# A change to a kernel

A Trainium2 kernel in raw Bass. Each change is traced through the code before it is run; then its result is given, and at the end why.

## The inputs

From the reference program:

~~~python
kernel_name = 'mk_gps_d2_gnn_r8_2fac3e'
~~~

The reference program's inputs, by name, type and shape:

~~~text
x: float32 [6250, 256]
src: int32 [106250]
dst: int32 [106250]
L0_gnn_W_left: float32 [512, 256]
L0_gnn_b_left: float32 [256]
L0_gnn_W_right: float32 [256, 256]
L0_mix_w_qkv: float32 [1536, 256]
L0_mix_w_out: float32 [256, 512]
L0_mix_b_out: float32 [256]
L0_ffn_Wr: float32 [256, 8]
L0_ffn_br: float32 [8]
L0_ffn_W1: float32 [8, 256, 256]
L0_ffn_b1: float32 [8, 256]
L0_ffn_g1: float32 [8, 256]
L0_ffn_be1: float32 [8, 256]
L0_ffn_m1: float32 [8, 256]
L0_ffn_v1: float32 [8, 256]
L0_ffn_W2: float32 [8, 256, 256]
L0_ffn_b2: float32 [8, 256]
L0_ffn_g2: float32 [8, 256]
L0_ffn_be2: float32 [8, 256]
L0_ffn_m2: float32 [8, 256]
L0_ffn_v2: float32 [8, 256]
L0_ffn_Wo: float32 [8, 256, 256]
L0_ffn_bo: float32 [8, 256]
L1_gnn_W: float32 [256, 256]
L1_gnn_b: float32 [256]
L1_gnn_mag_w: float32 [1, 256]
L1_gnn_mag_b: float32 [1]
L1_gnn_attn_w: float32 [1, 512]
L1_mix_W_qkv: float32 [256, 384]
L1_mix_W_out: float32 [128, 256]
L1_mix_b_out: float32 [256]
L1_ffn_router_w: float32 [8, 256]
L1_ffn_w1: float32 [8, 256, 256]
L1_ffn_b1: float32 [8, 256]
L1_ffn_w2: float32 [8, 256, 256]
L1_ffn_b2: float32 [8, 256]
~~~

## The kernel

This version passes the check below. Parts that the changes do not touch are left out, as marked.

~~~python
from contextlib import ExitStack
import concourse.bass as bass
from concourse import mybir
F32 = mybir.dt.float32
F16 = mybir.dt.float16
I32 = mybir.dt.int32
ALU = mybir.AluOpType
ACT = mybir.ActivationFunctionType
AX = mybir.AxisListType.X
P = 128
N = 6250
E = 106250
D = 256
KD = D // P
T = 125
NT = N // T
PAIRS = NT // 2
TP = 2 * T
CH = 18
WIN = CH * P
# ... lines 21 to 26 left out
HD0 = 64
# ... lines 28 to 32 left out
LN_EPS = 1e-5
# ... lines 34 to 36 left out
def col(ap, n):
    return ap.unsqueeze(2).to_broadcast([ap.shape[0], ap.shape[1], n])
def mid(ap, n):
    return ap.unsqueeze(1).to_broadcast([ap.shape[0], n, ap.shape[1]])
ROOT_STEPS = 11
def inverse_root(dve, step, y, x, t):
    step(dve.tensor_scalar(t.bitcast(I32), x.bitcast(I32), 1, None, ALU.logical_shift_right))
    step(dve.tensor_scalar(y.bitcast(I32), t.bitcast(I32), -1.0, float(0x5F3759DF), ALU.mult, ALU.add))
    for _ in range(3):
        step(dve.tensor_tensor(t, y, y, ALU.mult))
        step(dve.scalar_tensor_tensor(t, t, -0.5, x, ALU.mult, ALU.mult))
        step(dve.scalar_tensor_tensor(y, t, 1.5, y, ALU.add, ALU.mult))
def gps_kernel(nc, a, out):
    ctx = ExitStack()
    with ctx:
        def sb(name, shape, dt=F32):
            return ctx.enter_context(nc.sbuf_tensor(name, shape, dt))
        def sem(name):
            return ctx.enter_context(nc.semaphore(name))
# ... lines 56 to 60 left out
        xtab = nc.dram_tensor("xtab", (N, 2 * D), F16).ap()
        xnT_d = nc.dram_tensor("xnT_d", (P, KD, N), F32).ap()
# ... lines 63 to 72 left out
        kT_all = sb("kT_all", [P, N])
        v_all = sb("v_all", [T, NT, HID1])
        ring = sb("ring", [P, 2, CH, ROW1])
# ... lines 76 to 79 left out
        srcw = sb("srcw", [P, NT * CH], I32)
        relw = sb("relw", [P, NT * CH])
        idx = sb("idx", [P, 2, CH], I32)
        ident = sb("ident", [P, P])
        ones = sb("ones", [P, P])
        ones16 = sb("ones16", [P, 1], F16)
        zeros = sb("zeros", [P, 512])
        iota = sb("iota", [P, T])
        thr = sb("thr", [P, NT])
# ... lines 89 to 108 left out
        flag = sb("flag", [1, 1], I32)
        ht_all = sb("ht_all", [T, NT])
        iota8 = sb("iota8", [T, EX])
        fl = sb("fl", [P, 4])
        lay = sb("lay", [P, 512])
        nothing = sb("nothing", [1, 96])
        xin = sb("xin", [T, 2, D])
        xT = sb("xT", [P, KD, TP])
        base = sb("base", [T, 2, D])
        st = sb("st", [T, 2, 6])
        mv = sb("mv", [T, 2, 2])
        rs = sb("rs", [T, 2])
        nb = sb("nb", [T, 2])
# ... lines 122 to 129 left out
        sm = sb("sm", [T, 24, 2])
# ... lines 131 to 133 left out
        ps = [ctx.enter_context(nc.psum_tensor(f"ps{i}", [P, 512], F32)) for i in range(8)]
# ... lines 135 to 139 left out
        wkvT = f2[:, 2048:2048 + 2 * KV0].rearrange("p (k d) -> p k d", k=KD)
# ... lines 141 to 145 left out
        load_experts0 = sem("load_experts0")
        load_experts1 = sem("load_experts1")
# ... lines 148 to 153 left out
        asum = kT_all[:, 648:649]
        bfull = kT_all[:, 656:656 + 2 * T].rearrange("p (t n) -> p t n", t=2)
        magb = kT_all[0:T, 910:911]
        wright = kT_all[:, 1024:1024 + 2 * D].rearrange("p (k d) -> p k d", k=KD)
        wmean = kT_all[:, 1600:1632]
        bnt = kT_all[:, 1664:1664 + 64].rearrange("p (l v n) -> p l v n", l=2, v=2)
        dst_all = v_all[:, :, :].rearrange("p t d -> p (t d)")[:, 0:850].bitcast(I32)
        dstf = v_all[:, :, :].rearrange("p t d -> p (t d)")[:, 900:985]
# ... lines 162 to 170 stand in the diff
        for k in range(KD):
            for g in range(2):
                turns.append((wkvT[:, k, 512 * g:512 * g + 512],
                              [(wqkv0[:, 4 + 4 * g + r, k * P:k * P + P], P) for r in range(4)]))
# ... lines 175 to 187 left out
        def carry(engine):
# ... lines 189 to 191 left out
            if engine.engine == nc.gpsimd.engine:
                return engine.tensor_tensor(target, nothing[0:1, 0:1], nothing[0:1, 1:2], ALU.add)
            return engine.memset(target, 0.0)
# ... lines 195 to 200 stand in the diff
        turned_copied = sem("turned_copied")
        s_dve = sem("setup_dve")
        s_count = sem("setup_counted")
# ... lines 204 to 206 left out
        s_match = sem("setup_matches")
        windows = sem("windows_loaded")
        nslow_zero = sem("nslow_zero")
        with nc.Block() as block:
            @block.sync
            def _(sp):
# ... lines 213 to 242 left out
                sp.dma_start(Wo[:, :, :, :], a["L0_ffn_Wo"].rearrange("e (k p) d -> p e k d", p=P)).then_inc(load_experts0, 16)
                sp.wait_ge(zeroed, 1)
                for k in range(PAIRS):
# ... lines 246 to 257 stand in the diff
                pool.memset(ident[:, :], 0.0).then_inc(made, 1)
                pool.memset(ones[:, :], 1.0).then_inc(made, 1)
                pool.memset(nothing[:, 0:2], 0.0).then_inc(made, 1)
                pool.memset(ones16[:, :], 1.0).then_inc(made, 1)
                pool.memset(hrow[:, :, D:D + 1], 1.0).then_inc(made, 1)
                pool.iota(idx[:, 0, 0:1], pattern=[[0, 1]], base=0, channel_multiplier=0).then_inc(made, 1)
                pool.iota(kT_all[:, 2000:2000 + T].bitcast(I32), pattern=[[1, T]], base=0, channel_multiplier=0).then_inc(made, 1)
                pool.iota(kT_all[:, 2200:2200 + NT].bitcast(I32), pattern=[[T, NT]], base=0, channel_multiplier=0).then_inc(made, 1)
                pool.wait_ge(made, 8)
# ... lines 267 to 269 left out
            def _(dve):
                n = [0]
                def step(ins):
                    n[0] += 1
                    ins.then_inc(s_dve, 1)
                    dve.wait_ge(s_dve, n[0])
# ... lines 276 to 311 left out
                step(dve.tensor_reduce(asum, asq, AX, ALU.add))
                dve.tensor_copy(bfull, col(bcol, T)).then_inc(s_count, 1)
# ... lines 314 to 316 left out
                step(dve.tensor_copy(c3[:, 0:1], magb))
                step(dve.tensor_copy(asum, ps[5][:, 16:17]))
                inverse_root(dve, step, hbound[:, :], asum, asq[:, 0:1])
# ... lines 320 to 338 stand in the diff
                pe.wait_ge(s_count, 1)
                pe.matmul(ps[4][0:1, 0:NT], ones[0:T, 0:1], cnt, start=True, stop=True).then_inc(s_norm, 1)
                pe.wait_ge(load_setup, 16 * setup_loads[0])
# ... lines 342 to 349 left out
                pe.wait_ge(s_count, 2)
                for k in range(KD):
                    for o in range(2):
                        pe.matmul(ps[5][:, 2 * k:2 * k + 2], gnnW[:, o, k * P:k * P + P], acol[:, :, o],
                                  start=(o == 0), stop=(o == 1))
# ... lines 355 to 367 stand in the diff
        xTp = [xT[:, :, 0:T], xT[:, :, T:TP]]
        a_load = [sem("a_x_loaded_0"), sem("a_x_loaded_1")]
        a_norm = sem("a_stats_mean")
        a_root = sem("a_root_steps")
        a_nb = sem("a_shift")
# ... lines 373 to 382 stand in the diff
        a_ms = sem("a_mean_squares")
        a_r = sem("a_kv_var_product")
        a_v = sem("a_v_scaled")
        a_dots = sem("a_dots")
# ... lines 387 to 430 stand in the diff
                    for u in range(2):
                        t = i * 2 + u
                        pool.wait_ge(a_hi, t + 1)
                        pool.tensor_tensor(x16[:, u, D:2 * D], xn[:, u, :], x16[:, u, 0:D], ALU.subtract)\
# ... lines 435 to 517 stand in the diff
            def _(dve):
                dve.memset(dsb, 0.0).then_inc(f_copied, 1)
                dve.wait_ge(f_copied, 1)
                for h in range(2):
                    r = slice(HD0 * h, HD0 * h + HD0)
                    dve.tensor_scalar(dsb[r, :, r], ps[6][r, :].rearrange("p (q d) -> p q d", q=4)[:, :, r],
                                      1.0 / N, None, ALU.mult).then_inc(f_copied, 1)
                dve.wait_ge(f_product, 1)
                for g in range(2):
                    dve.tensor_copy(gsb[:, 2 * g:2 * g + 2, :].rearrange("p q d -> p (q d)"), ps[g][:, :])\
                        .then_inc(f_copied, 1)
# ... lines 529 to 534 stand in the diff
                for q in range(4):
                    last = pe.matmul(ps[q // 2][:, (q % 2) * D:(q % 2) * D + D], dsb[:, q, :], woutT[:, q, :],
                                     start=True, stop=True)
                last.then_inc(f_product, 1)
                pe.wait_ge(f_copied, 5)
                for k in range(KD):
                    for q in range(4):
# ... lines 542 to 547 stand in the diff
                for w, name in ((W1, "L0_ffn_W1"), (W2, "L0_ffn_W2")):
                    sp.dma_start(w[:, :, :, :], a[name].rearrange("e (k p) d -> p e k d", p=P))\
                        .then_inc(load_experts0, 16)
# ... lines 551 to 567 left out
        with nc.Block() as block:
# ... lines 569 to 596 left out
            def _(dve):
                with flagged(dve):
                    with dve.Fori(0, NT) as t:
                        done = [0]
                        def step(ins, before=t * G_TILE):
                            done[0] += 1
                            ins.then_inc(g_dve, 1)
                            dve.wait_ge(g_dve, before + done[0])
# ... lines 605 to 706 left out
        tmpp = zeros[0:T, :].rearrange("p (u d) -> p u d", u=2)
        smp = sb("smp", [T, 8, 2])
        stp = sb("stp", [T, 2, 6])
        mvp = sb("mvp", [T, 2, 2])
        wE = sb("wE", [T, 2, EX])
# ... lines 712 to 756 stand in the diff
                def load_front(i):
                    wait(sp, made, 1)
                    wait(sp, b_hn, 2 * i)
                    sp.dma_start(base[:, :, :], pair_rows(nslow_d, i)).then_inc(b_base, 16)
                    wait(sp, made, 1)
                    wait(sp, b_xb, i)
                    sp.dma_start(xin[:, :, :], pair_rows(a["x"], i)).then_inc(b_x, 16)
                    wait(sp, made, 1)
                    wait(sp, b_lin, i)
                    sp.dma_start(xT[:, :, :], xnT_d[:, :, bass.ds(i * TP, TP)]).then_inc(b_xT, 16)
# ... lines 767 to 778 left out
                def body(j, front, post, ahead):
                    if post:
                        store_x2(j - 1)
                    if ahead:
                        load_front(j + 2)
                    if post:
                        store_h(j - 1)
# ... lines 786 to 794 left out
            def _(pool):
                def gather(i):
                    for u in range(2):
                        t = i * 2 + u
                        wait(pool, b_seg, t - 1)
                        wait(pool, b_rows[u], 16 * CH * i)
                        pool.tensor_copy(idx[:, u, :], srcw[:, bass.ds(t * CH, CH)]).then_inc(b_idx, 1)
                        wait_apart(pool, b_idx, t + 1)
                        for c in range(CH):
                            pool.indirect_dma_start(
                                ring16[:, u, c, 0:2 * D], None, xtab,
                                bass.IndirectOffsetOnAxis(ap=idx[:, u, c:c + 1], axis=0)).then_inc(b_rows[u], 16)
                gather(0)
                with pool.Fori(1, PAIRS) as i:
# ... lines 809 to 815 stand in the diff
                            last = pe.matmul(ps[bank][:, m * D:m * D + TP], w[:, e, k, m * P:m * P + P],
                                             rhs[:, k, :], start=(k == 0), stop=(k == KD - 1))
                    last.then_inc(done, 1)
                def segment_sums(i):
                    for u in range(2):
                        t = i * 2 + u
                        wait(pe, b_rows[u], 16 * CH * (i + 1))
# ... lines 823 to 837 left out
                def linear(i):
                    wait(pe, b_xT, 16 * (i + 1))
                    wait(pe, b_hnT, i + 1)
                    for u in range(2):
                        for k in range(2 * KD):
                            src = xT if k < KD else hnT
# ... lines 844 to 872 left out
                def keys_values(p):
                    wait(pe, b_x2T, p + 1)
                    for k in range(KD):
                        pe.matmul(ps[6][:, 0:TP], wqkv1[:, k, HID1:2 * HID1], x2T[:, k, :],
                                  start=(k == 0), stop=(k == KD - 1))
                    for u in range(2):
                        for k in range(KD):
                            pe.matmul(ps[6][0:T, TP + u * HID1:TP + u * HID1 + HID1],
                                      x2T[:, k, u * T:u * T + T], wqkv1[:, k, 2 * HID1:3 * HID1],
                                      start=(k == 0), stop=(k == KD - 1))
                    for u in range(2):
                        for k in range(KD):
                            last = pe.matmul(ps[6][0:T, KV_EXT + 3 * u:KV_EXT + 3 * u + 3],
                                             x2T[:, k, u * T:u * T + T], wg3[:, k, :],
                                             start=(k == 0), stop=(k == KD - 1))
                    last.then_inc(b_kv, 1)
# ... lines 889 to 899 left out
                def body(j, front, post, ahead):
                    fronts = {0: segment_sums, 2: turn_mean, 3: linear, 5: turn_x1, 6: logits, 7: turn_weights,
                              8: expert_biases}
                    posts = {1: turn_x2, 2: keys_values, 4: raw_h}
                    def slot(s):
                        if post and s in posts:
                            posts[s](j - 1)
                        if front and s in fronts:
                            fronts[s](j + 1)
                    wait(pe, b_in, j + 1)
                    wait(pe, b_h1, 2 * EX * j)
                    hidden(W1, uT, 0, 2, b_A)
                    slot(0)
                    for e in range(EX):
                        n = EX * j + e
                        if e + 1 < EX:
                            wait(pe, b_h1, 2 * n + 2)
                            hidden(W1, uT, e + 1, 2, b_A)
                        wait(pe, b_h1, 2 * n + 2)
                        wait(pe, b_h2, 2 * n)
                        hidden(W2, h1, e, 3, b_B)
                        if e:
                            out_of(j, e - 1)
                        slot(e + 1)
                    out_of(j, EX - 1)
                def out_of(j, e):
# ... lines 926 to 928 left out
                    for u in range(2):
                        for k in range(KD):
                            last = pe.matmul(ps[4 + e % 2][0:T, u * D:u * D + D], h2[:, k, u * T:u * T + T],
# ... lines 932 to 937 stand in the diff
            @block.scalar
            def _(act):
                def copy_mean(i):
                    wait(act, b_hnTp, i + 1)
                    act.copy(hnT[:, :, :], turned_pair(7)).then_inc(b_hnT, 1)
                def normalize_x1(i):
                    wait(act, b_nb, i + 1)
                    for u in range(2):
                        act.activation(xn[:, u, :], xf[:, u, :], ACT.Identity, bias=nb[:, u:u + 1],
                                       scale=rs[:, u:u + 1]).then_inc(b_u, 1)
# ... lines 948 to 986 left out
                def body(j, front, post, ahead):
                    fronts = {2: copy_mean, 4: normalize_x1, 5: copy_x1, 8: copy_weights}
                    posts = {0: normalize_x2, 1: copy_x2, 2: copy_keys_values, 3: magnitude_exp}
                    def slot(s):
                        if post and s in posts:
                            posts[s](j - 1)
                        if front and s in fronts:
                            fronts[s](j + 1)
                    relu(j, 0, 2, 0, h1, b_A, b_B, EX * j, b_h1)
                    slot(0)
                    for e in range(EX):
                        n = EX * j + e
                        if e + 1 < EX:
                            relu(j, e + 1, 2, 0, h1, b_A, b_B, n + 1, b_h1)
                            if e + 1 == EX - 1 and front:
                                router_exp(j + 1)
                                hand_on(j + 1)
                        elif front:
                            copy_weights(j + 1)
                        relu(j, e, 3, 1, h2, b_B, b_Y, n, b_h2)
                        if e + 1 < EX:
                            slot(e + 1)
# ... lines 1009 to 1020 left out
            def _(dve):
# ... lines 1022 to 1104 left out
                def squares(p):
                    wait(dve, b_hr, p + 1)
                    wait(dve, b_h, 3 * p)
                    dve.tensor_tensor(tmpp[:, :, :], bank2(6), mid(gb[:, :], 2), ALU.add).then_inc(b_hb, 1)
                    wait(dve, b_hb, p + 1)
                    wait(dve, b_x2Tp, p + 1)
                    for u in range(2):
                        dve.tensor_tensor_reduce(xnp[:, u, :], tmpp[:, u, :], tmpp[:, u, :], 1.0, 0.0, ALU.mult,
                                                 ALU.add, smp[:, 1, u:u + 1]).then_inc(b_ss, 1)
                def scaled_h(p):
                    wait(dve, b_ss, 2 * p + 2)
                    steps = [0]
                    def step(ins):
                        steps[0] += 1
                        ins.then_inc(b_normp, 1)
                        dve.wait_ge(b_normp, POST_STEPS * p + NORM_STEPS + steps[0])
# ... lines 1121 to 1234 left out
        with nc.Block() as block:
# ... lines 1236 to 1278 left out
            def _(pe):
# ... lines 1280 to 1284 left out
                with pe.Fori(0, PAIRS) as i:
# ... lines 1286 to 1291 left out
                    for u in range(2):
                        pe.matmul(ps[1][:, 0:HID1], ekT[:, u, :], v_all[:, bass.ds(i * 2 + u, 1), :],
                                  start=False, stop=False, skip_group_check=True)
                        last = pe.matmul(ps[2][:, 0:1], ekT[:, u, :], ones[0:T, 0:1], start=False, stop=False,
                                         skip_group_check=True)
# ... lines 1297 to 1323 left out
        with nc.Block() as block:
# ... lines 1325 to 1368 left out
            def _(dve):
                with flagged(dve):
                    with dve.Fori(0, NT) as t:
                        done = [0]
                        def step(ins, before=t * I_TILE):
                            done[0] += 1
                            ins.then_inc(i_dve, 1)
                            dve.wait_ge(i_dve, before + done[0])
# ... lines 1377 to 1450 left out
        with nc.Block() as block:
            @block.sync
            def _(sp):
# ... lines 1454 to 1463 left out
                def store(p):
                    wait(sp, made, 1)
                    wait(sp, c_acc, 2 * EX * (p + 1))
                    sp.dma_start(pair_rows(out, p), x4).then_inc(c_out, 16)
                def body(j, front, post, ahead):
                    if post:
                        store(j - 1)
                    if ahead:
                        load_front(j + 2)
# ... lines 1473 to 1478 left out
            def _(pool):
                def gather(i):
                    for u in range(2):
                        t = i * 2 + u
                        wait(pool, c_agg, t - 1)
                        wait(pool, c_rows[u], 16 * CH * i)
                        pool.tensor_copy(idx[:, u, :], srcw[:, bass.ds(t * CH, CH)]).then_inc(c_idx, 1)
                        wait_apart(pool, c_idx, t + 1)
                        for c in range(CH):
                            pool.indirect_dma_start(
                                ring[:, u, c, :], None, htab,
                                bass.IndirectOffsetOnAxis(ap=idx[:, u, c:c + 1], axis=0)).then_inc(c_rows[u], 16)
                gather(0)
                with pool.Fori(1, PAIRS) as i:
# ... lines 1493 to 1499 stand in the diff
                    wait(pe, c_E, CH * t)
                    pe.transpose(ps[3][0:T, 0:P], vm[:, u, :], ident[:, :]).then_inc(c_vT, 1)
                def shift_row(i, u):
                    wait(pe, c_dg, 2 * i + u + 1)
                    pe.matmul(ps[3][:, P:P + T], ones[0:T, :], dg[:, u, :], start=True, stop=True).then_inc(c_row, 1)
# ... lines 1505 to 1542 left out
                def hidden(j, e):
                    wait(pe, c_g, 2 * (EX * j + e) - 2)
                    bank = 2 if e % 2 == 0 else 6
# ... lines 1546 to 1550 left out
                def body(j, front, post, ahead):
# ... lines 1552 to 1556 left out
                    for e in range(EX):
                        n = EX * j + e
                        src = h1 if e % 2 == 0 else h2
# ... lines 1560 to 1595 left out
                    stage(0)
                for u in range(2):
                    turn_max(1, u)
# ... lines 1599 to 1604 stand in the diff
                def edge_exp(i, u):
                    t = 2 * i + u
                    wait(act, c_row, t + 1)
                    wait(act, c_vm, t + 1)
                    for c in range(CH):
                        act.activation(big[:, u, c, :], ps[3][:, P:P + T], ACT.Exp,
                                       bias=ring[:, u, c, D + 1:D + 2]).then_inc(c_E, 1)
# ... lines 1612 to 1634 left out
                def gelu(j, e):
# ... lines 1636 to 1638 left out
                    bank = 2 if e % 2 == 0 else 6
# ... lines 1640 to 1643 left out
                def body(j, front, post, ahead):
                    for e in range(5):
                        gelu(j, e)
                    if ahead:
                        edge_exp(j + 2, 0)
                    if front:
                        tanh(j + 1)
                    gelu(j, 5)
                    if front:
                        normalize_x3(j + 1)
                    gelu(j, 6)
                    if front:
                        copy_x3(j + 1)
                    gelu(j, 7)
                    if front:
                        router_exp(j + 1)
                        hand_on(j + 1)
                        copy_weights(j + 1)
                    if ahead:
                        edge_exp(j + 2, 1)
# ... lines 1664 to 1671 left out
            def _(dve):
                def steps(semaphore, before):
                    done = [0]
                    def step(ins):
                        done[0] += 1
                        ins.then_inc(semaphore, 1)
                        dve.wait_ge(semaphore, before + done[0])
# ... lines 1679 to 1698 left out
                def shift(i, u):
# ... lines 1700 to 1887 left out
~~~

## The check

Each version is built for the chip and then run in the instruction-level simulator with its race detector on. The run must end, and the outputs must be finite and agree with the reference within bounds. A version can fail by a data race, a semaphore race, a deadlock, NaN or inf, wrong values, a read of memory that it has not written, or a refusal by the build. The simulator fills memory that was never written with NaN and refuses most reads of bytes that still belong to an earlier tile.

## Change 1, to the kernel above

~~~diff
--- before.py
+++ after.py
@@ -162,9 +162,9 @@
         cnt = v_all[:, :, :].rearrange("p t d -> p (t d)")[:, 1000:1050]
         startf = v_all[:, :, :].rearrange("p t d -> p (t d)")[0:1, 1100:1150]
         starti = v_all[:, :, :].rearrange("p t d -> p (t d)")[0:1, 1200:1250].bitcast(I32)
-        dstw = ring[:, 0, :, :].rearrange("p c d -> p (c d)")[:, 0:NT * CH].bitcast(I32)
-        ge = ring[:, 0, :, :].rearrange("p c d -> p (c d)")[:, 1000:1000 + NT * CH]
-        lt = ring[:, 0, :, :].rearrange("p c d -> p (c d)")[:, 2000:2000 + NT * CH]
+        dstw = kT_all[:, 4500:4500 + NT * CH].bitcast(I32)
+        ge = kT_all[:, 1600:1600 + NT * CH]
+        lt = kT_all[:, 2600:2600 + NT * CH]
         cmp = ring[0:T, :, :, :].rearrange("p u c d -> p (u c d)")[:, 0:NT * 85]\
             .rearrange("p (t s) -> p t s", t=NT)
         turns = []
@@ -195,6 +195,45 @@
         def wait_apart(engine, semaphore, value):
             engine.wait_ge(semaphore, value)
             return carry(engine)
+        def wait(engine, semaphore, value):
+            if not isinstance(value, int) or value > 0:
+                engine.wait_ge(semaphore, value)
+        def bank2(n):
+            return ps[n][0:T, :].rearrange("p (u d) -> p u d", u=2)
+        def turned_pair(n):
+            return ps[n][:, 0:KD * TP].rearrange("p (k n) -> p k n", k=KD)
+        def transpose_pair(pe, bank, src):
+            for u in range(2):
+                for k in range(KD):
+                    last = pe.transpose(ps[bank][:, k * TP + u * T:k * TP + u * T + T],
+                                        src[:, u, k * P:k * P + P], ident[0:T, 0:T])
+            return last
+        NORM_STEPS = 5 + ROOT_STEPS
+        def norm(dve, x, s, m, v, w, y, shift, counted, n, free, done):
+            for u in range(2):
+                dve.bn_stats(s[:, u, :], x[:, u, :]).then_inc(counted, 1)
+            wait_apart(dve, counted, n + 2)
+            for u in range(2):
+                dve.bn_aggr(m[:, u, :], s[:, u, :]).then_inc(counted, 1)
+            dve.wait_ge(counted, n + 4)
+            if free is not None:
+                wait(dve, *free)
+            dve.tensor_scalar(v, m[:, :, 1], LN_EPS, None, ALU.add).then_inc(counted, 1)
+            dve.wait_ge(counted, n + 5)
+            steps = [0]
+            def step(ins):
+                steps[0] += 1
+                ins.then_inc(counted, 1)
+                dve.wait_ge(counted, n + 5 + steps[0])
+            inverse_root(dve, step, y, v, w)
+            dve.scalar_tensor_tensor(shift, m[:, :, 0], -1.0, y, ALU.mult, ALU.mult).then_inc(done, 1)
+        LAST = PAIRS - 1
+        def pipeline(engine, body):
+            body(0, True, False, True)
+            with engine.Fori(1, LAST - 1) as j:
+                body(j, True, True, True)
+            body(LAST - 1, True, True, False)
+            body(LAST, False, True, False)
         made = sem("made")
         zeroed = sem("zeroed")
         turned = sem("turned")
@@ -246,12 +285,6 @@
                     sp.dma_start(nslow_d[k * TP:k * TP + TP, :].rearrange("(u p) d -> p u d", u=2), zeros[0:T, :].rearrange("p (u d) -> p u d", u=2))\
                         .then_inc(nslow_zero, 16)
                 sp.wait_ge(s_start, 1)
-                with sp.Fori(0, NT) as t:
-                    start = sp.value_load(starti[0:1, bass.ds(t, 1)], min_val=0, max_val=E - WIN)
-                    sp.dma_start(srcw[:, bass.ds(t * CH, CH)],
-                                 a["src"][bass.ds(start, WIN)].rearrange("(p c) -> p c", p=P)).then_inc(windows, 16)
-                    sp.dma_start(dstw[:, bass.ds(t * CH, CH)],
-                                 a["dst"][bass.ds(start, WIN)].rearrange("(p c) -> p c", p=P)).then_inc(windows, 16)
                 sp.wait_ge(nslow_zero, 16 * PAIRS)
             @block.gpsimd
             def _(pool):
@@ -320,19 +353,6 @@
                 step(dve.tensor_tensor(hbound[:, :], hbound[:, :], asum, ALU.mult))
                 step(dve.tensor_scalar(hbound[:, :], hbound[:, :], 1.51, 1.0, ALU.mult, ALU.add))
                 step(dve.tensor_scalar(nbound[:, :], hbound[:, :], -1.0, None, ALU.mult))
-                dve.wait_ge(windows, 32 * NT)
-                step(dve.tensor_copy(relw[:, :], dstw))
-                rel3 = relw[:, :].rearrange("p (t c) -> p t c", t=NT)
-                step(dve.tensor_tensor(rel3, rel3, col(thr[:, :], CH), ALU.subtract))
-                step(dve.tensor_scalar(ge, relw[:, :], 0.0, None, ALU.is_ge))
-                step(dve.tensor_scalar(lt, relw[:, :], float(T), None, ALU.is_lt))
-                step(dve.tensor_tensor(ge, ge, lt, ALU.mult))
-                dve.tensor_reduce(fl[:, 0:1], ge, AX, ALU.add).then_inc(s_count, 1)
-                dve.wait_ge(s_match, 1)
-                step(dve.tensor_scalar(fl[:, 1:2], ps[6][:, 0:1], float(E), None, ALU.not_equal))
-                step(dve.tensor_scalar(fl[:, 2:3], fl[:, 1:2], -1.0, 1.0, ALU.mult, ALU.add))
-                step(dve.tensor_scalar(relw[:, :], relw[:, :], fl[:, 2:3], fl[:, 1:2], ALU.mult, ALU.subtract))
-                step(dve.tensor_copy(flag[:, :], fl[0:1, 1:2]))
             @block.tensor
             def _(pe):
                 pe.wait_ge(made, 9)
@@ -355,13 +375,12 @@
                 for o in range(2):
                     pe.matmul(ps[5][0:T, 8:10], bfull[:, o, :], acol[:, :, o], start=(o == 0), stop=(o == 1))
                 pe.matmul(ps[5][:, 16:17], ones[:, :], asum, start=True, stop=True).then_inc(s_a, 1)
-                pe.wait_ge(s_count, 3)
-                pe.matmul(ps[6][:, 0:1], ones[:, :], fl[:, 0:1], start=True, stop=True).then_inc(s_match, 1)
         sq = big[0:T, :, :, :].rearrange("p u c d -> p u (c d)")[:, :, 0:KV0]
         kc = ring[0:T, 0, :, :].rearrange("p c d -> p (c d)")[:, 0:1024].rearrange("p (u d) -> p u d", u=2)
         vc = ring[0:T, 0, :, :].rearrange("p c d -> p (c d)")[:, 1024:2048].rearrange("p (u d) -> p u d", u=2)
         x16 = ring[0:T, 1, :, :].rearrange("p c d -> p (c d)")[:, 0:512].bitcast(F16)\
             .rearrange("p (u d) -> p u d", u=2)
+        vr = v_all[:, :, :].rearrange("p t d -> p (t d)")[:, 2048:3072].rearrange("p (u d) -> p u d", u=2)
         rk = ring[0:T, 1, :, :].rearrange("p c d -> p (c d)")[:, 600:640].rearrange("p (u d) -> p u d", u=2)
         rk8, rk8y, rk8t = (ring[0:T, 1, :, :].rearrange("p c d -> p (c d)")[:, n:n + 16]
                            .rearrange("p (u d) -> p u d", u=2) for n in (700, 716, 732))
@@ -373,10 +392,10 @@
         a_xn = sem("a_xn")
         a_hi = sem("a_hi")
         a_lo = sem("a_lo")
-        a_tab = sem("a_table_stored")
+        a_tab = [sem("a_table_stored_0"), sem("a_table_stored_1")]
         a_tr = sem("a_turned")
         a_xT = sem("a_xT")
-        a_xTs = sem("a_xT_stored")
+        a_xTs = [sem("a_xT_stored_0"), sem("a_xT_stored_1")]
         a_kv = sem("a_kv")
         a_k = sem("a_k_copied")
         a_sq = sem("a_squares")
@@ -387,44 +406,75 @@
         with nc.Block() as block:
             @block.sync
             def _(sp):
-                with sp.Fori(0, PAIRS) as i:
+                def load(i):
+                    for u in range(2):
+                        wait(sp, made, 1)
+                        wait(sp, a_xn, 2 * i - 1 + u)
+                        sp.dma_start(xin[:, u, :], a["x"][bass.ds((2 * i + u) * T, T), :]).then_inc(a_load[u], 16)
+                def window(t):
+                    start = sp.value_load(starti[0:1, bass.ds(t, 1)], min_val=0, max_val=E - WIN)
+                    sp.dma_start(srcw[:, bass.ds(t * CH, CH)],
+                                 a["src"][bass.ds(start, WIN)].rearrange("(p c) -> p c", p=P)).then_inc(windows, 16)
+                    sp.dma_start(dstw[:, bass.ds(t * CH, CH)],
+                                 a["dst"][bass.ds(start, WIN)].rearrange("(p c) -> p c", p=P)).then_inc(windows, 16)
+                def store(i):
                     for u in range(2):
                         t = i * 2 + u
-                        sp.wait_ge(made, 1)
-                        sp.wait_ge(a_xn, t - u)
-                        sp.dma_start(xin[:, u, :], a["x"][bass.ds(t * T, T), :]).then_inc(a_load[u], 16)
-                    for u in range(2):
-                        t = i * 2 + u
-                        sp.wait_ge(made, 1)
-                        sp.wait_ge(a_lo, t + 1)
-                        sp.wait_ge(a_hi, t + 1)
-                        sp.dma_start(xtab[bass.ds(t * T, T), :], x16[:, u, :]).then_inc(a_tab, 16)
-                        sp.wait_ge(made, 1)
-                        sp.wait_ge(a_xT, t + 1)
-                        sp.dma_start(xnT_d[:, :, bass.ds(t * T, T)], xTp[u]).then_inc(a_xTs, 16)
-                sp.wait_ge(a_tab, 16 * NT)
-                sp.wait_ge(a_xTs, 16 * NT)
+                        wait(sp, made, 1)
+                        wait(sp, a_lo, t + 1)
+                        wait(sp, a_hi, t + 1)
+                        sp.dma_start(xtab[bass.ds(t * T, T), :], x16[:, u, :]).then_inc(a_tab[u], 16)
+                        wait(sp, made, 1)
+                        wait(sp, a_xT, t + 1)
+                        sp.dma_start(xnT_d[:, :, bass.ds(t * T, T)], xTp[u]).then_inc(a_xTs[u], 16)
+                def body(i):
+                    load(i + 1)
+                    window(2 * i)
+                    window(2 * i + 1)
+                    store(i)
+                load(0)
+                body(0)
+                with sp.Fori(1, LAST) as i:
+                    body(i)
+                window(2 * LAST)
+                window(2 * LAST + 1)
+                store(LAST)
+                for u in range(2):
+                    sp.wait_ge(a_tab[u], 16 * PAIRS)
+                    sp.wait_ge(a_xTs[u], 16 * PAIRS)
             @block.scalar
             def _(act):
-                with act.Fori(0, PAIRS) as i:
+                def normalize(i):
                     for u in range(2):
                         t = i * 2 + u
-                        act.wait_ge(a_nb, i + 1)
-                        act.wait_ge(a_lo, t - u)
-                        act.wait_ge(a_tr, t - u)
+                        wait(act, a_nb, i + 1)
+                        wait(act, a_lo, t - 1)
+                        wait(act, a_tr, t - 1)
                         act.activation(xn[:, u, :], xin[:, u, :], ACT.Identity, bias=nb[:, u:u + 1],
                                        scale=rs[:, u:u + 1]).then_inc(a_xn, 1)
-                        act.wait_ge(a_tab, 16 * (t - u))
-                        act.wait_ge(a_xn, t + 1)
+                        wait(act, a_tab[u], 16 * i)
+                        wait(act, a_xn, t + 1)
                         act.copy(x16[:, u, 0:D], xn[:, u, :]).then_inc(a_hi, 1)
-                    for u in range(2):
-                        t = i * 2 + u
-                        act.wait_ge(a_kv, t + 1)
-                        act.wait_ge(a_ms, t - u)
-                        act.activation(sq[:, u, 0:512], ps[2 * u][0:T, :], ACT.Square).then_inc(a_sq, 1)
-                        act.activation(sq[:, u, 512:1024], ps[2 * u + 1][0:T, :], ACT.Square).then_inc(a_sq, 1)
-                        act.wait_ge(a_dots, t - u)
-                        act.copy(kc[:, u, :], ps[2 * u][0:T, :]).then_inc(a_k, 1)
+                def squares(i, u):
+                    t = i * 2 + u
+                    wait(act, a_kv, t + 1)
+                    wait(act, a_ms, t - 1)
+                    act.activation(sq[:, u, 0:512], ps[2 * u][0:T, :], ACT.Square).then_inc(a_sq, 1)
+                    act.activation(sq[:, u, 512:1024], ps[2 * u + 1][0:T, :], ACT.Square).then_inc(a_sq, 1)
+                    wait(act, a_dots, t - 1)
+                    act.copy(kc[:, u, :], ps[2 * u][0:T, :]).then_inc(a_k, 1)
+                    wait(act, a_v, t - 1)
+                    act.copy(vr[:, u, :], ps[2 * u + 1][0:T, :]).then_inc(a_k, 1)
+                def body(i):
+                    squares(i, 0)
+                    normalize(i + 1)
+                    squares(i, 1)
+                normalize(0)
+                body(0)
+                with act.Fori(1, LAST) as i:
+                    body(i)
+                squares(LAST, 0)
+                squares(LAST, 1)
             @block.gpsimd
             def _(pool):
                 with pool.Fori(0, PAIRS) as i:
@@ -435,83 +485,101 @@
                             .then_inc(a_lo, 1)
             @block.vector
             def _(dve):
-                with dve.Fori(0, PAIRS) as i:
+                def moments(i):
+                    for u in range(2):
+                        wait(dve, a_load[u], 16 * (i + 1))
+                    norm(dve, xin, st, mv, sm[:, 14, :], sm[:, 15, :], rs[:, :], nb[:, :], a_norm, NORM_STEPS * i,
+                         (a_xn, 2 * i), a_nb)
+                def copy_turned(i):
+                    for u in range(2):
+                        t = i * 2 + u
+                        wait(dve, a_tr, t + 1)
+                        wait(dve, a_xTs[u], 16 * i)
+                        wait(dve, a_kv, t - 1)
+                        dve.tensor_copy(xTp[u], ps[4 + u][:, 0:2 * T].rearrange("p (k n) -> p k n", k=KD))\
+                            .then_inc(a_xT, 1)
+                def scale_values(i):
+                    for u in range(2):
+                        wait(dve, a_sq, 4 * i + 2 * u + 2)
+                        dve.tensor_reduce(rk[:, u, 0:16], sq[:, u, :].rearrange("p (h d) -> p h d", d=HD0),
+                                          AX, ALU.add).then_inc(a_ms, 1)
+                    wait(dve, a_ms, 2 * i + 2)
+                    dve.tensor_scalar(rk[:, :, 0:16], rk[:, :, 0:16], 1.0 / HD0, LN_EPS, ALU.mult, ALU.add)\
+                        .then_inc(a_r, 1)
+                    wait(dve, a_r, 2 * i + 1)
+                    dve.tensor_tensor(rk8, rk[:, :, 0:8], rk[:, :, 8:16], ALU.mult).then_inc(a_r, 1)
+                    wait(dve, a_r, 2 * i + 2)
                     done = [0]
                     def step(ins):
                         done[0] += 1
                         ins.then_inc(a_root, 1)
-                        dve.wait_ge(a_root, (2 * ROOT_STEPS + 1) * i + done[0])
-                    for u in range(2):
-                        dve.wait_ge(a_load[u], 16 * (i + 1))
-                        dve.bn_stats(st[:, u, :], xin[:, u, :]).then_inc(a_norm, 1)
-                    wait_apart(dve, a_norm, 4 * i + 2)
-                    for u in range(2):
-                        dve.bn_aggr(mv[:, u, :], st[:, u, :]).then_inc(a_norm, 1)
-                    dve.wait_ge(a_norm, 4 * i + 4)
-                    dve.wait_ge(a_xn, 2 * i)
-                    step(dve.tensor_scalar(sm[:, 14, :], mv[:, :, 1], LN_EPS, None, ALU.add))
-                    inverse_root(dve, step, rs[:, :], sm[:, 14, :], sm[:, 15, :])
-                    dve.scalar_tensor_tensor(nb[:, :], mv[:, :, 0], -1.0, rs[:, :], ALU.mult, ALU.mult)\
-                        .then_inc(a_nb, 1)
-                    for u in range(2):
-                        t = i * 2 + u
-                        dve.wait_ge(a_tr, t + 1)
-                        dve.wait_ge(a_xTs, 16 * (t - u))
-                        dve.wait_ge(a_kv, t - u)
-                        dve.tensor_copy(xTp[u], ps[4 + u][:, 0:2 * T].rearrange("p (k n) -> p k n", k=KD))\
-                            .then_inc(a_xT, 1)
-                    for u in range(2):
-                        dve.wait_ge(a_sq, 4 * i + 2 * u + 2)
-                        dve.tensor_reduce(rk[:, u, 0:16], sq[:, u, :].rearrange("p (h d) -> p h d", d=HD0),
-                                          AX, ALU.add).then_inc(a_ms, 1)
-                    dve.wait_ge(a_ms, 2 * i + 2)
-                    dve.tensor_scalar(rk[:, :, 0:16], rk[:, :, 0:16], 1.0 / HD0, LN_EPS, ALU.mult, ALU.add)\
-                        .then_inc(a_r, 1)
-                    dve.wait_ge(a_r, 2 * i + 1)
-                    dve.tensor_tensor(rk8, rk[:, :, 0:8], rk[:, :, 8:16], ALU.mult).then_inc(a_r, 1)
-                    dve.wait_ge(a_r, 2 * i + 2)
+                        dve.wait_ge(a_root, ROOT_STEPS * i + done[0])
                     inverse_root(dve, step, rk8y, rk8, rk8t)
-                    dve.wait_ge(a_dots, 2 * i)
-                    for u in range(2):
+                    wait(dve, a_dots, 2 * i)
+                    for u in range(2):
+                        wait(dve, a_k, 4 * i + 2 * u + 2)
                         dve.tensor_tensor(vc[:, u, :].rearrange("p (h d) -> p h d", d=HD0),
-                                          ps[2 * u + 1][0:T, :].rearrange("p (h d) -> p h d", d=HD0),
+                                          vr[:, u, :].rearrange("p (h d) -> p h d", d=HD0),
                                           col(rk8y[:, u, :], HD0), ALU.mult).then_inc(a_v, 1)
+                def body(i):
+                    moments(i + 1)
+                    scale_values(i)
+                    copy_turned(i + 1)
+                moments(0)
+                copy_turned(0)
+                body(0)
+                with dve.Fori(1, LAST) as i:
+                    body(i)
+                scale_values(LAST)
             @block.tensor
             def _(pe):
-                pe.matmul(ps[6][:, :], zeros[:, 0:P], zeros[:, :], start=True, stop=False,
-                          skip_group_check=True)
-                with pe.Fori(0, PAIRS) as i:
+                def turn(i):
                     for u in range(2):
                         t = i * 2 + u
-                        pe.wait_ge(a_xn, t + 1)
-                        pe.wait_ge(a_xT, t - u)
+                        wait(pe, a_xn, t + 1)
+                        wait(pe, a_xT, t - 1)
                         for k in range(KD):
                             last = pe.transpose(ps[4 + u][:, k * T:k * T + T], xn[:, u, k * P:k * P + P],
                                                 ident[0:T, 0:T])
                         last.then_inc(a_tr, 1)
+                def keys_values(i):
                     for u in range(2):
                         t = i * 2 + u
-                        pe.wait_ge(a_xT, t + 1)
-                        pe.wait_ge(a_k, t - u)
-                        pe.wait_ge(a_v, t - u)
+                        wait(pe, a_xT, t + 1)
+                        wait(pe, a_k, 2 * (t - 1))
                         for half in range(2):
                             for k in range(KD):
                                 last = pe.matmul(ps[2 * u + half][0:T, :], xTp[u][:, k, :],
                                                  wkvT[:, k, 512 * half:512 * half + 512],
                                                  start=(k == 0), stop=(k == KD - 1))
                         last.then_inc(a_kv, 1)
+                def dots(i):
                     for u in range(2):
                         t = i * 2 + u
-                        pe.wait_ge(a_k, t + 1)
-                        pe.wait_ge(a_v, t + 1)
+                        wait(pe, a_k, 2 * t + 2)
+                        wait(pe, a_v, t + 1)
                         for q in range(4):
                             last = pe.matmul(ps[6][:, q * P:q * P + P], vc[:, u, q * P:q * P + P],
                                              kc[:, u, q * P:q * P + P], start=False, stop=False,
                                              skip_group_check=True)
                         last.then_inc(a_dots, 1)
-        dsb = ring[:, 0, :, :].rearrange("p c d -> p (c d)")[:, 0:512].rearrange("p (q d) -> p q d", q=4)
-        gsb = ring[:, 0, :, :].rearrange("p c d -> p (c d)")[:, 512:1536].rearrange("p (q d) -> p q d", q=4)
+                pe.matmul(ps[6][:, :], zeros[:, 0:P], zeros[:, :], start=True, stop=False,
+                          skip_group_check=True)
+                turn(0)
+                keys_values(0)
+                turn(1)
+                with pe.Fori(1, LAST) as i:
+                    keys_values(i)
+                    turn(i + 1)
+                    dots(i - 1)
+                keys_values(LAST)
+                dots(LAST - 1)
+                dots(LAST)
+        dsb = kT_all[:, 0:512].rearrange("p (q d) -> p q d", q=4)
+        gsb = kT_all[:, 512:1536].rearrange("p (q d) -> p q d", q=4)
         f_copied = sem("f_copied")
+        f_steps = sem("f_window_steps")
+        f_found = sem("f_edges_counted")
         f_product = sem("f_product")
         with nc.Block() as block:
             @block.vector
@@ -529,6 +597,24 @@
                 dve.wait_ge(f_product, 2)
                 dve.tensor_tensor(WL[:, 0:KD, :], WL[:, 0:KD, :], ps[2][:, :].rearrange("p (k d) -> p k d", k=KD),
                                   ALU.add).then_inc(f_copied, 1)
+                n = [0]
+                def f_step(ins):
+                    n[0] += 1
+                    ins.then_inc(f_steps, 1)
+                    dve.wait_ge(f_steps, n[0])
+                dve.wait_ge(windows, 32 * NT)
+                f_step(dve.tensor_copy(relw[:, :], dstw))
+                rel3 = relw[:, :].rearrange("p (t c) -> p t c", t=NT)
+                f_step(dve.tensor_tensor(rel3, rel3, col(thr[:, :], CH), ALU.subtract))
+                f_step(dve.tensor_scalar(ge, relw[:, :], 0.0, None, ALU.is_ge))
+                f_step(dve.tensor_scalar(lt, relw[:, :], float(T), None, ALU.is_lt))
+                f_step(dve.tensor_tensor(ge, ge, lt, ALU.mult))
+                dve.tensor_reduce(fl[:, 0:1], ge, AX, ALU.add).then_inc(f_found, 1)
+                dve.wait_ge(s_match, 1)
+                f_step(dve.tensor_scalar(fl[:, 1:2], ps[7][:, 0:1], float(E), None, ALU.not_equal))
+                f_step(dve.tensor_scalar(fl[:, 2:3], fl[:, 1:2], -1.0, 1.0, ALU.mult, ALU.add))
+                f_step(dve.tensor_scalar(relw[:, :], relw[:, :], fl[:, 2:3], fl[:, 1:2], ALU.mult, ALU.subtract))
+                f_step(dve.tensor_copy(flag[:, :], fl[0:1, 1:2]))
             @block.tensor
             def _(pe):
                 pe.wait_ge(f_copied, 3)
@@ -542,6 +628,8 @@
                         last = pe.matmul(ps[2][:, k * D:k * D + D], wqkv0[:, q, k * P:k * P + P], gsb[:, q, :],
                                          start=(q == 0), stop=(q == 3))
                 last.then_inc(f_product, 1)
+                pe.wait_ge(f_found, 1)
+                pe.matmul(ps[7][:, 0:1], ones[:, :], fl[:, 0:1], start=True, stop=True).then_inc(s_match, 1)
             @block.sync
             def _(sp):
                 sp.wait_ge(f_product, 2)
@@ -712,45 +800,6 @@
         ext = sb("ext", [T, 2, 3])
         KV_EXT = TP + 2 * HID1
         CNT = 504
-        def wait(engine, semaphore, value):
-            if not isinstance(value, int) or value > 0:
-                engine.wait_ge(semaphore, value)
-        def bank2(n):
-            return ps[n][0:T, :].rearrange("p (u d) -> p u d", u=2)
-        def turned_pair(n):
-            return ps[n][:, 0:KD * TP].rearrange("p (k n) -> p k n", k=KD)
-        def transpose_pair(pe, bank, src):
-            for u in range(2):
-                for k in range(KD):
-                    last = pe.transpose(ps[bank][:, k * TP + u * T:k * TP + u * T + T],
-                                        src[:, u, k * P:k * P + P], ident[0:T, 0:T])
-            return last
-        NORM_STEPS = 5 + ROOT_STEPS
-        def norm(dve, x, s, m, v, w, y, shift, counted, n, free, done):
-            for u in range(2):
-                dve.bn_stats(s[:, u, :], x[:, u, :]).then_inc(counted, 1)
-            wait_apart(dve, counted, n + 2)
-            for u in range(2):
-                dve.bn_aggr(m[:, u, :], s[:, u, :]).then_inc(counted, 1)
-            dve.wait_ge(counted, n + 4)
-            if free is not None:
-                wait(dve, *free)
-            dve.tensor_scalar(v, m[:, :, 1], LN_EPS, None, ALU.add).then_inc(counted, 1)
-            dve.wait_ge(counted, n + 5)
-            steps = [0]
-            def step(ins):
-                steps[0] += 1
-                ins.then_inc(counted, 1)
-                dve.wait_ge(counted, n + 5 + steps[0])
-            inverse_root(dve, step, y, v, w)
-            dve.scalar_tensor_tensor(shift, m[:, :, 0], -1.0, y, ALU.mult, ALU.mult).then_inc(done, 1)
-        LAST = PAIRS - 1
-        def pipeline(engine, body):
-            body(0, True, False, True)
-            with engine.Fori(1, LAST - 1) as j:
-                body(j, True, True, True)
-            body(LAST - 1, True, True, False)
-            body(LAST, False, True, False)
         with nc.Block() as block:
             @block.sync
             def _(sp):
@@ -809,7 +858,6 @@
                     gather(i)
             @block.tensor
             def _(pe):
-                pe.wait_ge(load_experts0, 48)
                 def hidden(w, rhs, e, bank, done):
                     for m in range(KD):
                         for k in range(KD):
@@ -932,6 +980,7 @@
                                              Wo[:, e, k, :], start=(k == 0), stop=(k == KD - 1))
                     last.then_inc(b_Y, 1)
                 front_all(0)
+                pe.wait_ge(load_experts0, 48)
                 pipeline(pe, body)
                 for stage in (turn_x2, keys_values, raw_h):
                     stage(LAST)
@@ -1493,7 +1542,6 @@
                     gather(i)
             @block.tensor
             def _(pe):
-                pe.wait_ge(load_experts1, 64)
                 def turn_max(i, u):
                     t = 2 * i + u
                     wait(pe, c_vm, t + 1)
@@ -1599,6 +1647,7 @@
                     shift_row(1, u)
                     if u == 0:
                         weighted_sums(1, u)
+                pe.wait_ge(load_experts1, 64)
                 pipeline(pe, body)
             @block.scalar
             def _(act):
~~~

### Trace

1. Inventory, in diff order.
 - `dstw`, `ge`, `lt` move from `ring` to `kT_all` columns 4500:5400, 1600:2500, 2600:3500.
 - `wait`, `bank2`, `turned_pair`, `transpose_pair`, `norm`, `pipeline`, `LAST` move up.
 - Setup sync loses the window loop; setup vector loses the edge count; setup tensor loses the `ps[6]` match product.
 - New `vr` is `v_all` flat 2048:3072. `a_tab` and `a_xTs` become one semaphore per half.
 - Phase a is software-pipelined: sync (`load`, `window`, `store`), scalar (`squares`, `normalize`), vector (`moments`, `scale_values`, `copy_turned`), tensor (`turn`, `keys_values`, `dots`).
 - `dsb`, `gsb` move to `kT_all` 0:1536; phase f gains the edge count, with `f_steps`, `f_found`, `ps[7]`.
 - The waits on `load_experts0` and `load_experts1` move after the prologues.

2. Moved buffers. `kT_all` has 6250 columns, so 5400 fits. In phase f, `dsb` 0:512, `gsb` 512:1536, `ge` 1600:2500, `lt` 2600:3500 and `dstw` 4500:5400 are disjoint. `wmean` and `bnt` lie under `ge`; their readers are in left-out lines. `starti` is at `v_all` 1200:1250, below `vr` at 2048, so window loads in phase a still find it.

3. Window count. Prologue loads t=0,1; the loop i=1..23 loads 2..47; the tail loads 48,49. That is 50 trips at 32, which meets `dve.wait_ge(windows, 32 * NT)` = 1600 in phase f, before `dstw` is read.

4. `norm` count. Two `bn_stats`, two `bn_aggr`, one `tensor_scalar` and 11 root steps make 16 = `NORM_STEPS`, as the base `NORM_STEPS * i` needs. The rewrite of `rs` and `nb` at pair i is held by `(a_xn, 2 * i)`, which covers both activations of pair i-1.

5. Does `load(i)` overwrite `xin` too early? It waits `a_xn >= 2*i - 1 + u`: for i=1, u=0 that is 1, the activation t=0. For u=1 it is 2, the activation t=1. The statistics precede those through `a_nb`. Load i+1 cannot post on `a_load[u]` until pair i was consumed, so that count is unambiguous.

6. `x16` and `xTp`. `wait(act, a_tab[u], 16 * i)` requires the i earlier stores of half u; store i of that half needs `a_hi` t+1, which follows this wait. `wait(dve, a_xTs[u], 16 * i)` works alike. With per-half semaphores, the other half's DMA cannot fill the count. Both hold.

7. `vr`, `kc`, `vc`. `a_k` now rises by two per t: `dots` waits 2t+2, and vector waits 4i+2u+2, which is the same number. `keys_values` waits 2(t-1), so for t=2 it waits 2, both copies of t=0. The write of `vr` waits `a_v >= t-1`, the product two tiles back. These counts are right.

8. `rk8y` is rewritten in `scale_values(i+1)`, while the u=1 product of pair i read it. The highest `a_v` wait reached indirectly beforehand is 2i+1, in `squares(i+1,0)`. What remains is same-engine order: VectorE is strict FIFO by the Trainium skill's TensorE page, and many waited steps come between. This is a minor doubt.

9. Can the new engine orders all advance? Pair 0 first.
 - Tensor program: `turn(0)`, `keys_values(0)`, `turn(1)`, then in the loop `keys_values(i)`, `turn(i+1)`, `dots(i-1)`.
 - Scalar program: `normalize(0)`, `squares(0,0)`, `normalize(1)`, `squares(0,1)`, then `squares(i,0)`, `normalize(i+1)`, `squares(i,1)`.
 - `normalize(0)` brings `a_xn` to 2, `turn(0)` brings `a_tr` to 2, `copy_turned(0)` brings `a_xT` to 2, and `keys_values(0)` brings `a_kv` to 2.
 - `squares(0,0)` has t-1 = -1, so it skips its `a_ms`, `a_dots` and `a_v` waits.
 - `load(1)` passes at `a_xn` 1 and 2, and `moments(1)` raises `a_nb` to 2. `normalize(1)` needs `a_lo` and `a_tr` 1 then 2, and `a_tab[u]` 16. `store(0)` supplies the latter after `load(1)`. `a_xn` becomes 4.
 - `squares(0,1)` has t-1 = 0, so it skips those waits too; `a_k` becomes 4 and `a_sq` 4. `scale_values(0)` gives `a_ms` 2 and `a_v` 2.
 - `turn(1)` passes at `a_xn` 3 and 4, and `copy_turned(1)` brings `a_xT` to 4.

10. Trip i=1.
 - Tensor: `keys_values(1)` needs `a_xT` 3, 4 and `a_k` 2, 4, so it completes with `a_kv` = 4. Next is `turn(2)`: t=4, `wait(pe, a_xn, t + 1)` means `a_xn >= 5`. It stands at 4.
 - Scalar: `squares(1,0)` has t=2. `a_kv >= 3` and `a_ms >= 1` hold, so both Square activations go. Then `wait(act, a_dots, t - 1)` means `a_dots >= 1`.
 - `a_dots` is incremented only in `dots`. No `dots` precedes the loop, and `dots(0)` stands after `turn(2)` in this trip.
 - The fifth `a_xn` increment comes only from `normalize(2)`, which stands after `squares(1,0)` on scalar.

11. Could the `a_dots` wait be vacuous or satisfied otherwise? In the loop i is not a Python int, so `wait` emits it, with value 1 against a count of 0. Could `a_xn` reach 5 otherwise? Its only increment is the xn activation in `normalize`. Both waits precede their producers in the two in-order instruction streams, so a different timing cannot help. Tensor waits for scalar's `normalize(2)`; scalar waits for tensor's `dots(0)`. The cycle is closed.

12. The other engines cannot break it. Vector can finish `moments(2)`, since `load(3)` is not needed for it, and then stops in `scale_values(1)` at `a_sq >= 8`. Sync stops at `load(3)`, needing `a_xn` 5. Neither posts `a_dots` or `a_xn`.

13. Phase f, briefly. `ge` reduces to `fl[:, 0:1]` with `f_found`, tensor multiplies into `ps[7]` and posts `s_match`, and vector waits 1 before reading it. This is consistent. The expert waits still precede `pipeline(pe, body)`, the printed reader of W1 and W2.

14. Weighing. The `rk8y` reuse is a mere doubt, and the overlaps with left-out readers are unproven. The cycle between `wait(pe, a_xn, 5)` and `wait(act, a_dots, 1)` in the first loop trip of phase a is certain on every schedule. The forecast is a hang there.

Verdict before the run: it deadlocks (chance of passing: 4 in 100).

### Result

The version deadlocked.

~~~text
DeadlockException: Deadlock detected!
simulate(): machine quiescent with 9 timeline(s) still parked — deadlock:
  Core 0: PE waits for ACT, ACT waits for PE.
  The program has branches, so an instruction said to be still to come may never run.
  Core 0: PE is stuck at I-1089 (RegisterAlu, just before kernel.py:542): a_xn (Sem121) is 4 and must be >= 5. ACT I-641 (Activation, kernel.py:453) would add 1, but comes 5 instructions after I-627, where ACT is stuck; 1 more instruction would add to it.
  Core 0: ACT is stuck at I-627 (TensorCopy, kernel.py:465): a_dots (Sem136) is 0 and must be >= 1. PE I-1114 (Matmult, kernel.py:562) would add 1, but comes 12 instructions after I-1089, where PE is stuck; 5 more instructions would add to it.
  Core 0: SP is stuck at I-7953 (FusedRegOps, just before kernel.py:413): a_xn (Sem121) is 4 and must be >= 5. ACT I-641 (Activation, kernel.py:453) would add 1, but comes 5 instructions after I-627, where ACT is stuck; 1 more instruction would add to it.
  Core 0: DVE is stuck at I-910 (TensorReduce, kernel.py:504): a_squares (Sem132) is 6 and must be >= 8. ACT I-624 (Activation, kernel.py:462) adds 1 on each pass of its loop, and ACT is stuck in that loop at I-627; 7 more instructions would add to it.
  Core 0: PL is stuck at I-698 (TensorTensor, kernel.p
~~~

## Trying a fix

Steps 10 and 11 found it: PE parks at `a_xn` 4 of 5 in `turn(i + 1)`, ACT at `a_dots` 0 of 1. `dots(i - 1)` must precede that turn; placed before `keys_values(i)`, here and in the tail, it also orders step 8's `rk8y` reuse.

~~~diff
--- before.py
+++ after.py
@@ -570,9 +570,9 @@
                 turn(1)
                 with pe.Fori(1, LAST) as i:
+                    dots(i - 1)
                     keys_values(i)
                     turn(i + 1)
-                    dots(i - 1)
+                dots(LAST - 1)
                 keys_values(LAST)
-                dots(LAST - 1)
                 dots(LAST)
         dsb = kT_all[:, 0:512].rearrange("p (q d) -> p q d", q=4)
~~~

`dots(i - 1)` needs `a_k` and `a_v` only from pair i-1, whose squares, copies and products need nothing later on tensor. Then `a_dots` is 2i before `squares(i, 0)` asks for 2i-1, and `normalize(i + 1)` can feed the turn. No count changes. The `a_v` wait now also precedes `a_kv` and the next `a_sq`. The remaining risk is a hidden fault in the moved expert waits or in buffers with left-out readers. Chance of passing: 82 in 100.

The patched version passed the check.

The run confirms that the cycle is gone and that no fault lay behind it in the simulator; the patched version was not run on a chip. "must precede that turn" is too strong: putting `normalize(i + 1)` before `squares(i, 0)` on ACT would also break the cycle. The patch cures the hang and hardly orders more than that needs: `keys_values(i)` already waited for the `a_xT` of `copy_turned(i)`, which stands after `scale_values(i - 1)` on vector. The tail swap was not tested alone.

## Why change 1 failed

The deciding rule comes from the code and the message: a wait cannot be met by an increment that lies behind it through another engine's wait. Before the change, each trip ran `turn(i)`, `keys_values(i)` and `dots(i)` for one pair, and ACT's `a_dots` wait asked only for 2i, which the previous trip had already supplied. A chip would hang too: the Trainium skill's TensorE page lets only LDWEIGHTS be pulled ahead, matmuls stay in program order, and ACT is strict FIFO.

The trace in hindsight. The forecast of the trace was right, and steps 10 and 11 decided it. Step 12 also matches the message in where it parks SP and DVE.

Step 2 left the readers of `wmean` and `bnt` open because those lines are left out; the patched version keeps these placements and met no fault there in its run. Step 8's doubt about `rk8y` is closed in the patched version by a printed chain: `dots(i)` waits `a_v` 2i+2 before `keys_values(i + 1)`, whose `a_kv` gates the squares that `scale_values(i + 1)` needs. In the failing version it was not run to an answer.

To carry over. When a per-engine loop is software-pipelined, run the first loop trip with the semaphore values left by the prologue, then a later trip and the tail, and check for each blocked wait that its producer does not stand, directly or through further engines, behind a wait on the blocked engine's own later work; here the order of `dots(i - 1)` and `turn(i + 1)` decided it.
